# A change to a kernel

A Trainium2 kernel in Tile. Each change is traced through the code before it is run; then its result is given, and at the end why.

## The inputs

From the reference program:

~~~python
kernel_name = 'mk_recurrent_d1_jaxref_r4_cca3bb'
_drawn_inputs = setup_inputs
def setup_inputs(seed: int=0):
    np.random.seed(seed)
    _w = jnp.asarray
    def _L0_attn_setup():
        import jax, jax.numpy as jnp
        import numpy as np
        BATCH, SEQ, D_MODEL, N_HEADS, D_HEAD = (2, 512, 512, 16, 128)
        ATTN_SCALE = np.sqrt(D_HEAD).astype(np.float32)
        IGNORE = jnp.float32(-100000.0)
        key = jax.random.key(seed)
        ks = jax.random.split(key, 5)
        init = 1.0 / np.sqrt(D_MODEL)
        return {'x': jax.random.normal(ks[0], (BATCH, SEQ, D_MODEL), jnp.float32), 'W_Q': jax.random.normal(ks[1], (N_HEADS, D_MODEL, D_HEAD), jnp.float32) * init, 'W_K': jax.random.normal(ks[2], (N_HEADS, D_MODEL, D_HEAD), jnp.float32) * init, 'W_V': jax.random.normal(ks[3], (N_HEADS, D_MODEL, D_HEAD), jnp.float32) * init, 'W_O': jax.random.normal(ks[4], (N_HEADS, D_HEAD, D_MODEL), jnp.float32) * init, 'b_Q': jnp.zeros((N_HEADS, D_HEAD), jnp.float32), 'b_K': jnp.zeros((N_HEADS, D_HEAD), jnp.float32), 'b_V': jnp.zeros((N_HEADS, D_HEAD), jnp.float32), 'b_O': jnp.zeros((D_MODEL,), jnp.float32)}
    _L0_attn_in = _L0_attn_setup()
    def _L0_ffn_setup():
        import jax, jax.numpy as jnp
        import numpy as np
        HIDDEN = 512
        INTER = 1408
        B, S = (2, 512)
        def _ternary(key, shape):
            return jax.random.randint(key, shape, -1, 2).astype(jnp.float32)
        key = jax.random.key(seed)
        ks = jax.random.split(key, 7)
        x = jax.random.normal(ks[0], (B, S, HIDDEN), dtype=jnp.float32)
        gate_w = _ternary(ks[1], (INTER, HIDDEN))
        up_w = _ternary(ks[2], (INTER, HIDDEN))
        down_w = _ternary(ks[3], (HIDDEN, INTER))
        gate_s = jax.random.uniform(ks[4], (INTER,), minval=0.01, maxval=0.1, dtype=jnp.float32)
        up_s = jax.random.uniform(ks[5], (INTER,), minval=0.01, maxval=0.1, dtype=jnp.float32)
        down_s = jax.random.uniform(ks[6], (HIDDEN,), minval=0.01, maxval=0.1, dtype=jnp.float32)
        return {'x': x, 'gate_w': gate_w, 'up_w': up_w, 'down_w': down_w, 'gate_s': gate_s, 'up_s': up_s, 'down_s': down_s}
    _L0_ffn_in = _L0_ffn_setup()
    _d = {'L0_attn_x': _L0_attn_in['x'], 'L0_attn_W_Q': _L0_attn_in['W_Q'], 'L0_attn_W_K': _L0_attn_in['W_K'], 'L0_attn_W_V': _L0_attn_in['W_V'], 'L0_attn_W_O': _L0_attn_in['W_O'], 'L0_attn_b_Q': _L0_attn_in['b_Q'], 'L0_attn_b_K': _L0_attn_in['b_K'], 'L0_attn_b_V': _L0_attn_in['b_V'], 'L0_attn_b_O': _L0_attn_in['b_O'], 'L0_ffn_gate_w': _L0_ffn_in['gate_w'], 'L0_ffn_up_w': _L0_ffn_in['up_w'], 'L0_ffn_down_w': _L0_ffn_in['down_w'], 'L0_ffn_gate_s': _L0_ffn_in['gate_s'], 'L0_ffn_up_s': _L0_ffn_in['up_s'], 'L0_ffn_down_s': _L0_ffn_in['down_s']}
    _x0 = _d['L0_attn_x']
    _d['L0_attn_x'] = jax.random.normal(jax.random.fold_in(jax.random.key(seed), 1), (4, 512, 512), dtype=_x0.dtype)
    del _x0
    return _d
def setup_inputs(seed=0):
    import zlib
    import numpy as np
    out = dict(_drawn_inputs(seed))
    spreads = {'L0_attn_b_Q': (0.0, 0.315),
     'L0_attn_b_K': (0.0, 0.8),
     'L0_attn_b_V': (0.0, 0.1),
     'L0_attn_b_O': (0.0, 0.1)}
    factors = {}
    for name, (base, spread) in spreads.items():
        noise = np.random.default_rng([zlib.crc32(name.encode()), seed]).standard_normal(out[name].shape)
        drawn = base * np.exp(spread * noise) if base else spread * noise
        out[name] = jnp.asarray(drawn.astype(out[name].dtype))
    for name, factor in factors.items():
        out[name] = (out[name] * factor).astype(out[name].dtype)
    return out
~~~

## The kernel

This version passes the check below.

~~~python
import math
from contextlib import ExitStack
import concourse.bass as bass
import concourse.tile as tile
from concourse import mybir
from concourse.bass import ts
from concourse.masks import make_causal_mask, make_identity
from concourse._compat import with_exitstack
F32 = mybir.dt.float32
F32R = mybir.dt.float32r
I32 = mybir.dt.int32
AF = mybir.ActivationFunctionType
ALU = mybir.AluOpType
AX = mybir.AxisListType
PSUM = bass.MemoryType.PSUM
P = 128
HG = 2
IGNORE = -100000.0
EPS = 1e-5
BIG = 3.0e38
WARM = 20
LINGER = 8
LOW_BITS = (1 << 12) - 1
class Split:
    def __init__(self, hi, lo):
        self.hi, self.lo = hi, lo
    def __getitem__(self, at):
        return Split(self.hi[at], self.lo[at])
    @property
    def hi32(self):
        return self.hi.bitcast(F32)
@with_exitstack
def kernel_body(
    ctx: ExitStack,
    tc: tile.TileContext,
    x: bass.AP,
    w_q: bass.AP,
    w_k: bass.AP,
    w_v: bass.AP,
    w_o: bass.AP,
    consts: bass.AP,
    b_o: bass.AP,
    gate_w: bass.AP,
    up_w: bass.AP,
    down_w: bass.AP,
    down_s: bass.AP,
    out: bass.AP,
):
    nc = tc.nc
    B, S, D = x.shape
    H, E = w_o.shape[0], w_o.shape[1]
    NF = gate_w.shape[0]
    ND = D // P
    NT = S // P
    NG = H // HG
    SCALE = 1.0 / math.sqrt(E)
    const = ctx.enter_context(tc.tile_pool(name="const", bufs=1))
    keep = ctx.enter_context(tc.tile_pool(name="keep", bufs=1))
    dram = ctx.enter_context(tc.tile_pool(name="dram", bufs=1, space=bass.MemoryType.DRAM))
    xnT = [
        Split(
            keep.tile([P, ND, S], F32R, name=f"xh{b}", tag=f"xh{b}"),
            keep.tile([P, ND, S], F32R, name=f"xl{b}", tag=f"xl{b}"),
        )
        for b in range(B)
    ]
    acc_d = [
        [dram.tile([P, D], F32, name=f"acc{b}_{t}", tag=f"acc{b}_{t}") for t in range(NT)]
        for b in range(B)
    ]
    def mm3(ps, a, b, first, last):
        nc.tensor.matmul(ps, a.hi, b.lo, start=first, stop=False)
        nc.tensor.matmul(ps, a.hi, b.hi, start=False, stop=False)
        nc.tensor.matmul(ps, a.lo, b.hi, start=False, stop=last)
    def mm3_all(ps, pairs):
        todo = [
            (getattr(a, i), getattr(b, k))
            for i, k in (("hi", "hi"), ("lo", "hi"), ("hi", "lo"))
            for a, b in pairs
        ]
        for n, (l, r) in enumerate(todo):
            nc.tensor.matmul(ps, l, r, start=n == 0, stop=n == len(todo) - 1)
            if side:
                side.pop(0)()
    side = []
    with ExitStack() as at:
        lnp = at.enter_context(tc.tile_pool(name="lnp", bufs=NT))
        small = at.enter_context(tc.tile_pool(name="small", bufs=8))
        rawp = at.enter_context(tc.tile_pool(name="rawp", bufs=4))
        wqkp = at.enter_context(tc.tile_pool(name="wqkp", bufs=2))
        wvop = at.enter_context(tc.tile_pool(name="wvop", bufs=1))
        qkp = at.enter_context(tc.tile_pool(name="qkp", bufs=1))
        vp = at.enter_context(tc.tile_pool(name="vp", bufs=2 * NT))
        pp = at.enter_context(tc.tile_pool(name="pp", bufs=1))
        zp = at.enter_context(tc.tile_pool(name="zp", bufs=HG + 1))
        ap = at.enter_context(tc.tile_pool(name="ap", bufs=4))
        ps_st = at.enter_context(tc.tile_pool(name="ps_st", bufs=3, space=PSUM))
        ps_mm = at.enter_context(tc.tile_pool(name="ps_mm", bufs=5, space=PSUM))
        x_in = {}
        def load_x(b, t):
            xt = lnp.tile([P, D], F32, name="xt", tag="xt")
            nc.sync.dma_start(out=xt, in_=x[b, ts(t, P), :])
            x_in[b, t] = xt
        ident = const.tile([P, P], F32, name="ident")
        mask = const.tile([P, S], F32, name="mask")
        eps = const.tile([P, 1], F32, name="eps")
        def load_const(src, shape, name):
            t = const.tile(shape, F32, name=name)
            nc.gpsimd.dma_start(out=t, in_=src)
            return t
        load_on = [nc.sync]
        def stage(src, name):
            r = rawp.tile([P, D], F32, name=name, tag="raw")
            load_on[0].dma_start(out=r, in_=src)
            return r
        def split_w(dst, raw, on=nc.gpsimd):
            nc.scalar.copy(dst.hi, raw)
            on.tensor_tensor(dst.lo, raw, dst.hi32, ALU.subtract)
        def flat(s):
            return Split(s.hi.rearrange("p c e -> p (c e)"), s.lo.rearrange("p c e -> p (c e)"))
        def weight(pool, shape, name, tag):
            return Split(
                pool.tile(shape, F32R, name=name + "h", tag=tag + "h"),
                pool.tile(shape, F32R, name=name + "l", tag=tag + "l"),
            )
        wq, wk, wv, wo = {}, {}, {}, {}
        pending = []
        def split_pending(n, on=nc.gpsimd):
            for due, dst, raw in [p for p in pending if p[0] <= n]:
                split_w(dst, raw, on)
            pending[:] = [p for p in pending if p[0] > n]
        def prepare(due, dst, src, name):
            pending.append((due, dst, stage(src, name)))
        def prepare_qk(h, due, due_k=None):
            for d, src, n, when in ((wq, w_q, "wq", due), (wk, w_k, "wk", due_k or due)):
                d[h] = weight(wqkp, [P, ND, E], f"{n}{h}", n)
                prepare(when, flat(d[h]), src[h].rearrange("p c e -> p (c e)"), f"{n}r{h}")
        def prepare_v(g, due):
            wv[g] = weight(wvop, [P, ND, HG * E], f"wv{g}", "wv")
            half = ND // 2
            for i in range(2):
                c = slice(i * half, (i + 1) * half)
                src = w_v[g][:, c, :].rearrange("p c e -> p (c e)")
                prepare(due, flat(wv[g][:, c, :]), src, f"wvr{g}_{i}")
        def prepare_o(g, due):
            wo[g] = weight(wvop, [P, HG, D], f"wo{g}", "wo")
            for i in range(HG):
                prepare(due, wo[g][:, i, :], w_o[g * HG + i], f"wor{g}_{i}")
        xn_of, lo_of = {}, {}
        mv_of, ln_of = {}, {}
        def ln_stats(b, tt):
            mv = small.tile([P, len(tt), 2], F32, name="mv")
            for k, t in enumerate(tt):
                st = small.tile([P, 6], F32, name="st")
                nc.vector.bn_stats(out=st, in_=x_in[b, t])
                nc.vector.bn_aggr(out=mv[:, k, :], in_=st)
            mv_of[b, tuple(tt)] = mv
        def ln_sd(b, tt):
            mv = mv_of.pop((b, tuple(tt)))
            sd = small.tile([P, len(tt)], F32, name="sd")
            nc.scalar.activation(sd, mv[:, :, 1], AF.Sqrt, bias=eps)
            for k, t in enumerate(tt):
                ln_of[b, t] = mv[:, k, :], sd[:, k : k + 1]
        def table(func):
            nc.scalar.activation(small.tile([P, 1], F32, name="junk"), eps, func)
        def warm_up(n=WARM):
            junk = ps_st.tile([P, NT, P], F32, name="warm", tag="st")
            for k in range(n):
                nc.tensor.transpose(junk[:, k % NT, :], ident, ident)
        def ln_normalize(b, t):
            xt = x_in.pop((b, t))
            mv, sd = ln_of.pop((b, t))
            rstd = small.tile([P, 1], F32, name="rstd")
            nc.vector.reciprocal(rstd, sd)
            xn = lnp.tile([P, D], F32, name="xn")
            nc.vector.tensor_scalar(xn, xt, mv[:, 0:1], rstd, ALU.subtract, ALU.mult)
            xn_of[b, t] = xn
        def ln_transpose(b, t):
            for step in ln_transposes(b, t):
                step()
        def ln_transposes(b, t):
            xn = xn_of.pop((b, t))
            pool, tag = ((ps_st, "st"), (ps_mm, "mm"))[t % 2]
            to = xnT[b][:, :, ts(t, P)]
            tr = []
            def step(c):
                if c == 0:
                    tr.append(pool.tile([P, ND, P], F32, name="tr", tag=tag))
                nc.tensor.transpose(tr[0][:, c, :], xn[:, ts(c, P)], ident)
                if c == ND - 1:
                    nc.scalar.copy(to.hi, tr[0])
                    lo_of[b, t] = lambda: nc.vector.tensor_tensor(
                        to.lo, tr[0], to.hi32, ALU.subtract
                    )
            return [lambda c=c: step(c) for c in range(ND)]
        def ln_low(b, t):
            lo_of.pop((b, t))()
        v_of = {}
        def project_v(g, b, t):
            ps = ps_mm.tile([P, HG * E], F32, name="psv", tag="mm")
            mm3_all(ps, [(xnT[b][:, c, ts(t, P)], wv[g][:, c, :]) for c in range(ND)])
            v = weight(vp, [P, HG * E], f"v{g}_{b}_{t}", "v")
            nc.scalar.copy(v.hi, ps)
            nc.vector.tensor_tensor(v.lo, ps, v.hi32, ALU.subtract)
            v_of.setdefault((g, b), []).append(v)
        def project(b, h, w, bias, name, parts=1):
            both = qkp.tile([P, 2, S], F32R, name=name, tag=name)
            q = Split(both[:, 0, :], both[:, 1, :])
            q.both = both
            for k in range(parts):
                at_ = ts(k, S // parts)
                ps = ps_mm.tile([P, S // parts], F32, name="ps" + name, tag="mm")
                mm3_all(ps, [(w[:, c, :], xnT[b][:, c, at_]) for c in range(ND)])
                yield
                nc.scalar.activation(q.hi[:, at_], ps, AF.Identity, bias=bias[:, h : h + 1])
                nc.vector.scalar_tensor_tensor(
                    q.lo[:, at_], ps, bias[:, h : h + 1], q.hi32[:, at_], ALU.add, ALU.subtract
                )
            yield q
        PACK = ((3,), (2,), (1, 0))
        Q = 32
        NQ = P // Q
        NS = NT * (NT + 1) // 2
        row = [t * (t + 1) // 2 * P for t in range(NT)]
        slot = [j * NT - j * (j - 1) // 2 for j in range(NT)]
        def softmax(qT, kT, between):
            p = pp.tile([P, NS * P], F32, name="p", tag="p")
            of = [p[:, row[t] : row[t] + (t + 1) * P] for t in range(NT)]
            nmax = {}
            for pack in PACK:
                sc = ps_st.tile([P, S], F32, name="sc", tag="st")
                at_ = 0
                where = {}
                for t in pack:
                    n = (t + 1) * P
                    where[t] = sc[:, at_ : at_ + n]
                    if t > 0:
                        mm3(where[t], qT[:, ts(t, P)], kT[:, :n], True, True)
                    at_ += n
                if 0 in pack:
                    two = sc[:, at_ - P : at_ + P]
                    nc.tensor.matmul(two, qT.hi[:, :P], kT.both[:, :, :P], start=True, stop=False)
                    nc.tensor.matmul(where[0], qT.lo[:, :P], kT.hi[:, :P], start=False, stop=True)
                for t in pack:
                    n = (t + 1) * P
                    add = mask[:, S - n :]
                    if t == 0:
                        add = small.tile([P, P], F32, name="add", bufs=1)
                        nc.vector.tensor_tensor(add, two[:, P:], mask[:, S - P :], ALU.add)
                    nmax[t] = small.tile([P, 1], F32, name="nmax", bufs=8)
                    nc.vector.tensor_tensor_reduce(
                        out=of[t],
                        in0=where[t],
                        in1=add,
                        scale=-SCALE,
                        scalar=BIG,
                        op0=ALU.add,
                        op1=ALU.min,
                        accum_out=nmax[t],
                    )
            for pack in PACK:
                for t in pack:
                    tot = small.tile([P, 1], F32, name="tot", bufs=8)
                    rtot = small.tile([P, 1], F32, name="rtot", bufs=8)
                    nc.scalar.activation(
                        of[t], of[t], AF.Exp, bias=nmax[t], scale=-1.0, accum_out=tot
                    )
                    nc.vector.reciprocal(rtot, tot)
                    if between:
                        between.pop(0)()
                    nc.gpsimd.tensor_scalar(of[t], of[t], rtot, 1.0, ALU.mult, ALU.mult)
            return of
        def turn_p(of):
            sq = pp.tile([P, NQ, NS, Q], F32, name="sq", tag="sq")
            for pack in PACK:
                for t in pack:
                    for j in range(0, t + 1, 2):
                        n = min(2, t + 1 - j)
                        s0 = slot[j] + t - j
                        step = slot[j + 1] + t - j - 1 - s0 if n > 1 else 1
                        src = of[t][:, j * P : (j + n) * P]
                        dst = sq[:, :, s0 : s0 + (n - 1) * step + 1 : step, :]
                        nc.vector.transpose(
                            dst.rearrange("p a s i -> p s a i"),
                            src.rearrange("p (s a i) -> p s a i", s=n, i=Q),
                        )
            by_query = dram.tile([NQ, Q, NQ, NS * Q], F32, name="turn", tag="turn", bufs=2)
            nc.sync.dma_start(
                out=by_query.rearrange("b j a s -> (b j) (a s)"),
                in_=sq.rearrange("p a s i -> p (a s i)"),
            )
            raw = pp.tile([P, NQ, NS * Q], F32, name="ptr", tag="ptr", bufs=2)
            for a in range(NQ):
                nc.sync.dma_start(
                    out=raw[ts(a, Q)], in_=by_query[:, :, a, :].rearrange("b j s -> j b s")
                )
            return raw
        def p_split():
            both = pp.tile([P, 2, NS, P], F32R, name="pt", tag="pt")
            pt = Split(both[:, 0], both[:, 1])
            pt.both = both
            return pt
        def split_p(raw, shared):
            pt = p_split()
            half = NQ // 2
            for k in range(0, NQ, half):
                src = raw[:, k : k + half].rearrange("p b (s i) -> p b s i", i=Q)
                def dst(part):
                    return part[:, :, k * Q : (k + half) * Q].rearrange(
                        "p s (b i) -> p b s i", i=Q
                    )
                nc.scalar.copy(dst(pt.hi), src)
                on = nc.gpsimd if shared and k == 0 else nc.vector
                on.tensor_tensor(dst(pt.lo), src, dst(pt.hi32), ALU.subtract)
            return pt
        def transpose_p(of):
            pt = p_split()
            pairs = [(j, t) for j in range(NT) for t in range(j, NT)]
            for s0 in range(0, NS, NT):
                n = min(NT, NS - s0)
                tr = ps_st.tile([P, n, P], F32, name="trp", tag="st")
                for k in range(n):
                    j, t = pairs[s0 + k]
                    nc.tensor.transpose(tr[:, k, :], of[t][:, ts(j, P)], ident)
                to = pt[:, s0 : s0 + n, :]
                nc.scalar.copy(to.hi, tr)
                nc.vector.tensor_tensor(to.lo, tr, to.hi32, ALU.subtract)
            return pt
        def attend(h, pt, vs, joined):
            z = ps_mm.tile([P, NT, P], F32, name="z", tag="mm")
            last = NT - 1
            e = ts(h % HG, E)
            s_ = slot[last]
            todo = []
            for part, other in (("hi", "hi"), ("lo", "hi"), ("hi", "lo")):
                for j in range(last) if joined else (0, last, *range(1, last)):
                    v = getattr(vs[j], part)[:, e]
                    p_ = getattr(pt, other)[:, slot[j] : slot[j] + NT - j, :]
                    todo.append((z[:, j:, :], v, p_))
            for k, (o, v, p_) in enumerate(todo):
                nc.tensor.matmul(o, v, p_, start=k == 0, stop=k == len(todo) - 1)
            if joined:
                z2 = ps_mm.tile([P, 2, P], F32, name="z2", tag="mm")
                nc.tensor.matmul(z2, vs[last].hi[:, e], pt.both[:, :, s_, :], start=True, stop=False)
                nc.tensor.matmul(
                    z2[:, 0], vs[last].lo[:, e], pt.hi[:, s_, :], start=False, stop=True
                )
            zT = weight(zp, [P, NT, P], f"z{h}", "z")
            bias = bv_sb[:, h : h + 1]
            def leave(at_, src):
                nc.scalar.activation(zT.hi[:, at_], src, AF.Identity, bias=bias)
                nc.vector.scalar_tensor_tensor(
                    zT.lo[:, at_], src, bias, zT.hi32[:, at_], ALU.add, ALU.subtract
                )
            if not joined:
                leave(slice(0, NT), z)
                return zT
            leave(slice(0, last), z[:, :last])
            rest = small.tile([P, 2, P], F32, name="rest", bufs=1)
            nc.scalar.copy(rest, z2)
            nc.vector.tensor_tensor(rest[:, 0], rest[:, 0], rest[:, 1], ALU.add)
            nc.vector.tensor_tensor(rest[:, 1], z[:, last], rest[:, 0], ALU.add)
            leave(last, rest[:, 1])
            return zT
        acc_in = {}
        def load_acc(g, b, t, a=None):
            if g > 0:
                if a is None:
                    a = ap.tile([P, D], F32, name="a", tag="a")
                nc.scalar.dma_start(out=a, in_=acc_d[b][t])
                acc_in[b, t] = a
        def project_out(g, b, t, zTs):
            ps = ps_mm.tile([P, D], F32, name="pso", tag="mm")
            for i in range(HG):
                mm3(ps, zTs[i][:, t, :], wo[g][:, i, :], i == 0, i == HG - 1)
            if g == 0:
                a = ap.tile([P, D], F32, name="a", tag="a")
                nc.vector.tensor_tensor(a, ps, bo_bc, ALU.add)
            else:
                a = acc_in.pop((b, t))
                nc.vector.tensor_tensor(a, ps, a, ALU.add)
            nc.sync.dma_start(out=acc_d[b][t], in_=a)
        def small_const():
            t = const.tile([P, 3 * H + 2 * NF], F32, name="consts")
            nc.scalar.dma_start(out=t, in_=consts)
            parts, at_ = [], 0
            for n in (H, H, H, NF, NF):
                parts.append(t[:, at_ : at_ + n])
                at_ += n
            return parts
        n_ffn = 3 * NF
        bits = const.tile([P, D], I32, name="bits")
        looks, looking = list(range(n_ffn)), []
        def load_look():
            if looks:
                k = looks.pop(0)
                src = (gate_w, up_w, down_w)[k % 3][k // 3]
                if k % 3 < 2:
                    src = src.rearrange("p c i -> p (c i)")
                raw = lnp.tile([P, D], F32, name=f"look{k}", tag="xt")
                nc.scalar.dma_start(out=raw, in_=src)
                looking.append(raw)
        def look():
            if looking:
                raw = looking.pop(0)
                nc.vector.tensor_tensor(bits, bits, raw.bitcast(I32), ALU.bitwise_or)
        def low_bits():
            nc.vector.tensor_single_scalar(bits, bits, LOW_BITS, ALU.bitwise_and)
            low = const.tile([P, 1], F32, name="low")
            nc.vector.tensor_reduce(low, bits, AX.X, ALU.max)
            return low
        def any_of(low):
            tot = ps_mm.tile([1, 1], F32, name="lows", tag="mm")
            nc.tensor.matmul(tot, low, ones, start=True, stop=True)
            got = const.tile([1, 1], I32, name="inexact")
            nc.vector.tensor_copy(got, tot)
            return got
        with tc.manual_schedule():
            nc.gpsimd.memset(eps, EPS)
            load_x(0, 0)
            load_x(0, 1)
            prepare_qk(0, -4, -3)
            load_x(0, 2)
            load_x(0, 3)
            prepare_v(0, -2)
            bq_sb, bk_sb, bv_sb, gs_sb, us_sb = small_const()
            table(AF.Sqrt)
            make_identity(nc, ident)
            warm_up()
            nc.gpsimd.memset(bits, 0)
            ones = const.tile([P, 1], F32, name="ones")
            nc.gpsimd.memset(ones, 1.0)
            nc.gpsimd.memset(mask, 0.0)
            make_causal_mask(nc, mask[:, S - P :], mask_val=IGNORE / SCALE)
            for t in range(2):
                ln_stats(0, [t])
                ln_sd(0, [t])
            ln_normalize(0, 0)
            ln_normalize(0, 1)
            split_pending(-4)
            ln_transpose(0, 0)
            ln_transpose(0, 1)
            split_pending(-3)
            ln_stats(0, [2, 3])
            ln_low(0, 0)
            ln_low(0, 1)
            ln_sd(0, [2, 3])
            table(AF.Exp)
            ln_normalize(0, 2)
            ln_normalize(0, 3)
            split_pending(-2, nc.vector)
            prepare_qk(1, -1)
            q_of = project(0, 0, wq[0], bq_sb, "q", 2)
            k_of = project(0, 0, wk[0], bk_sb, "k", 2)
            next(q_of)
            next(k_of)
            ln_transpose(0, 2)
            ln_transpose(0, 3)
            ln_low(0, 2)
            ln_low(0, 3)
            project_v(0, 0, 0)
            next(q_of)
            next(k_of)
            qT = next(q_of)
            kT = next(k_of)
            split_pending(-1)
            for t in range(NT):
                load_x(1, t)
            bo_bc = load_const(b_o.broadcast_to([P, D]), [P, D], "bo_bc")
            ds_bc = load_const(down_s.broadcast_to([P, D]), [P, D], "ds_bc")
            load_on[0] = nc.scalar
            heads = [(g, b, i) for g in range(NG) for b in range(B) for i in range(HG)]
            zs = {}
            inexact, before, raw = None, None, None
            def attend_last(before, pt):
                g, b, i = before
                joined = B * HG < heads.index(before) < len(heads) - 3
                zs.setdefault((g, b), []).append(attend(g * HG + i, pt, v_of[g, b], joined))
            for n, (g, b, i) in enumerate(heads):
                h = g * HG + i
                nxt = heads[n + 1] if n + 1 < len(heads) else None
                gb = g * B + b
                prev = divmod(gb - 1, B) if gb > 0 else None
                ln_next = g == 0 and i == 0 and b + 1 < B
                ln_b = None
                if g == 0 and (b, i) == (0, 0):
                    ln_b = 1
                if g == 0 and i == HG - 1 and b + 2 < B:
                    ln_b = b + 2
                def fill(ks):
                    for t in ks:
                        if i == 0 and not (n == 0 and t == 0):
                            project_v(g, b, t)
                        if i == HG - 1 and prev is not None:
                            project_out(*prev, t, zs[prev])
                early = n < HG * HG or nxt is None
                if n == 1:
                    pt = split_p(raw, B * HG < n < len(heads) - 2)
                norms = [lambda t=t: ln_normalize(b + 1, t) for t in range(NT)] if ln_next else []
                of = softmax(qT, kT, norms if n > 0 else [])
                if n > 1 and early:
                    pt = split_p(raw, B * HG < n < len(heads) - 2)
                look()
                half = NT // 2 if nxt is not None else NT - 1
                fill(range(0, half))
                if nxt is not None:
                    raw_next = turn_p(of)
                if not early:
                    pt = split_p(raw, B * HG < n < len(heads) - 2)
                split_pending(n)
                if prev is not None:
                    cut = NT // 2 if n + HG < len(heads) else NT - 1
                    for t in range(cut) if i == 0 else range(cut, NT):
                        load_acc(*prev, t)
                if nxt is None:
                    for k, tag in enumerate(("wvh", "wvl")):
                        two = wvop.tile([P, 2, D], F32, name=f"a_last{k}", tag=tag)
                        for t in range(2):
                            load_acc(g, b, 2 * k + t, two[:, t, :])
                per_g = B * HG
                if (b, i) == (0, HG - 1):
                    prepare_o(g, n + 1)
                if g + 1 < NG:
                    if (b, i) == (1, HG - 1):
                        prepare_qk((g + 1) * HG, (g + 1) * per_g - 2)
                    if (b, i) == (2, HG - 1):
                        prepare_v(g + 1, (g + 1) * per_g - 1)
                    if (b, i) == (B - 1, 0):
                        prepare_qk((g + 1) * HG + 1, (g + 1) * per_g - 1)
                if g > 0:
                    load_look()
                if nxt is not None:
                    if ln_b is not None and n != 1:
                        ln_stats(ln_b, range(NT))
                    nh = nxt[0] * HG + nxt[2]
                    *_, qT = project(nxt[1], nh, wq[nh], bq_sb, "q")
                    if n == 0:
                        ln_sd(ln_b, range(NT))
                        table(AF.Exp)
                    while norms:
                        norms.pop(0)()
                if nxt is not None:
                    *_, kT = project(nxt[1], nh, wk[nh], bk_sb, "k")
                    raw = raw_next
                if before is not None:
                    attend_last(before, pt)
                if n == 1:
                    ln_stats(ln_b, range(NT))
                if ln_b is not None and n > 0:
                    ln_sd(ln_b, range(NT))
                    table(AF.Exp)
                if ln_next:
                    for t in range(NT):
                        side.extend(ln_transposes(b + 1, t))
                        side.append(lambda t=t: ln_low(b + 1, t))
                    fill(range(half, NT))
                    while side:
                        side.pop(0)()
                    if b + 2 < B:
                        for t in range(NT):
                            load_x(b + 2, t)
                if nxt is None:
                    pt = transpose_p(of)
                if not ln_next:
                    fill(range(half, NT))
                before = g, b, i
                if n == len(heads) - 4:
                    assert not looks and not looking
                    low = low_bits()
                if n == len(heads) - 3:
                    inexact = any_of(low)
            last = (NG - 1, B - 1)
            zs[last].append(attend(H - 1, pt, v_of[last], False))
            for t in range(NT):
                project_out(*last, t, zs[last])
            warm_up(LINGER)
    def ffn(exact):
        with ExitStack() as ff:
            fraw = None if exact else ff.enter_context(tc.tile_pool(name="fraw", bufs=2))
            fw = ff.enter_context(tc.tile_pool(name="fw", bufs=6 if exact else 2))
            wdp = ff.enter_context(tc.tile_pool(name="wdp", bufs=1))
            hp = ff.enter_context(tc.tile_pool(name="hp", bufs=NF + 1))
            fp = ff.enter_context(tc.tile_pool(name="fp", bufs=2))
            fa = ff.enter_context(tc.tile_pool(name="fa", bufs=NT if exact else 2))
            ps_g = ff.enter_context(tc.tile_pool(name="ps_g", bufs=2, space=PSUM))
            ps_d = ff.enter_context(tc.tile_pool(name="ps_d", bufs=2, space=PSUM))
            def fsplit(pool, shape, name, tag):
                return Split(
                    pool.tile(shape, F32R, name=name + "h", tag=tag + "h"),
                    pool.tile(shape, F32R, name=name + "l", tag=tag + "l"),
                )
            def fweight(pool, src, name, tag):
                hi = pool.tile([P, D], F32R, name=name + "h", tag=tag + "h")
                if exact:
                    nc.gpsimd.dma_start(out=hi, in_=src)
                    return Split(hi, None)
                lo = pool.tile([P, D], F32R, name=name + "l", tag=tag + "l")
                raw = fraw.tile([P, D], F32, name="r" + name, tag="fraw")
                nc.sync.dma_start(out=raw, in_=src)
                nc.scalar.copy(hi, raw)
                nc.vector.tensor_tensor(lo, raw, hi.bitcast(F32), ALU.subtract)
                return Split(hi, lo)
            def mm(ps, acts, w, weights_stay, first, last):
                pairs = [(acts.lo, w.hi), (acts.hi, w.hi)]
                if not exact:
                    pairs.append((acts.hi, w.lo))
                for k, (a, b) in enumerate(pairs):
                    l, r = (b, a) if weights_stay else (a, b)
                    nc.tensor.matmul(
                        ps, l, r, start=first and k == 0, stop=last and k == len(pairs) - 1
                    )
            wd, hid = {}, {}
            def gate_up(b, f):
                ps = {}
                ws = {}
                for n, src in (("g", gate_w), ("u", up_w)):
                    ws[n] = fweight(fw, src[f].rearrange("p c i -> p (c i)"), f"w{n}{f}", "w" + n)
                if b == 0 and f >= NF // 2:
                    for k in range(2 * (f - NF // 2), min(NF, 2 * (f - NF // 2 + 1))):
                        wd[k] = fweight(wdp, down_w[k], f"wd{k}", f"wd{k}")
                for n in "gu":
                    ps[n] = ps_g.tile([P, S], F32, name="p" + n, tag="p" + n)
                    w = Split(ws[n].hi.rearrange("p (c i) -> p c i", i=P),
                              None if exact else ws[n].lo.rearrange("p (c i) -> p c i", i=P))
                    for c in range(ND):
                        mm(ps[n], xnT[b][:, c, :],
                           Split(w.hi[:, c, :], None if exact else w.lo[:, c, :]),
                           True, c == 0, c == ND - 1)
                sg = fp.tile([P, S], F32, name="sg")
                nc.scalar.activation(sg, ps["g"], AF.Silu, scale=gs_sb[:, f : f + 1])
                hd = fp.tile([P, S], F32, name="hd")
                nc.vector.scalar_tensor_tensor(
                    hd, ps["u"], us_sb[:, f : f + 1], sg, ALU.mult, ALU.mult
                )
                s = fsplit(hp, [P, S], f"h{f}", "h")
                nc.scalar.copy(s.hi, hd)
                nc.vector.tensor_tensor(s.lo, hd, s.hi32, ALU.subtract)
                hid.setdefault(b, []).append(s)
            tail_in = {}
            def load_tail(b, tt):
                for t in tt:
                    a = fa.tile([P, D], F32, name="fa")
                    nc.sync.dma_start(out=a, in_=acc_d[b][t])
                    xt = fa.tile([P, D], F32, name="fx")
                    nc.sync.dma_start(out=xt, in_=x[b, ts(t, P), :])
                    tail_in[b, t] = a, xt
            def down(b, t, parts=1):
                if not exact:
                    load_tail(b, [t])
                a, xt = tail_in.pop((b, t))
                o = fp.tile([P, D], F32, name="o")
                for k in range(parts):
                    c = ts(k, D // parts)
                    pd = ps_d.tile([P, D // parts], F32, name="pd")
                    for f in range(NF):
                        w = Split(wd[f].hi[:, c], None if exact else wd[f].lo[:, c])
                        mm(pd, hid[b][f][:, ts(t, P)], w, False, f == 0, f == NF - 1)
                    nc.vector.tensor_tensor(o[:, c], pd, ds_bc[:, c], ALU.mult)
                    nc.scalar.activation(o[:, c], o[:, c], AF.Silu)
                    nc.vector.tensor_tensor(o[:, c], o[:, c], a[:, c], ALU.mult)
                    nc.vector.tensor_tensor(o[:, c], o[:, c], xt[:, c], ALU.add)
                    nc.sync.dma_start(out=out[b, ts(t, P), c], in_=o[:, c])
            with tc.manual_schedule():
                for b in range(B):
                    for f in range(NF):
                        gate_up(b, f)
                        if f == 0 and b > 0:
                            for t in range(NT):
                                down(b - 1, t)
                    if exact:
                        load_tail(b, range(NT))
                for t in range(NT):
                    down(B - 1, t, 2 if t == NT - 1 else 1)
    flag = nc.values_load(inexact, min_val=0, max_val=P * LOW_BITS)
    with tc.If(flag == 0) as cond:
        ffn(True)
    with cond.Else():
        ffn(False)
def kernel(**inputs):
    import numpy as np
    import concourse.bacc as bacc
    from concourse.bass_utils import run_bass_kernel_spmd
    a = {k: np.asarray(v) for k, v in inputs.items()}
    x = a["L0_attn_x"]
    H, D, E = a["L0_attn_W_Q"].shape
    F = a["L0_ffn_gate_w"].shape[0]
    ND, NF = D // P, F // P
    def by_head(w):
        return w.reshape(H, ND, P, E).transpose(0, 2, 1, 3)
    def by_chunk(w):
        return w.reshape(NF, P, ND, P).transpose(0, 3, 2, 1)
    laid = {
        "x": x,
        "w_q": by_head(a["L0_attn_W_Q"]),
        "w_k": by_head(a["L0_attn_W_K"]),
        "w_v": a["L0_attn_W_V"]
        .reshape(H // HG, HG, ND, P, E)
        .transpose(0, 3, 2, 1, 4)
        .reshape(H // HG, P, ND, HG * E),
        "w_o": a["L0_attn_W_O"],
        "consts": np.concatenate(
            [
                a["L0_attn_b_Q"].T,
                a["L0_attn_b_K"].T,
                a["L0_attn_b_V"].T,
                a["L0_ffn_gate_s"].reshape(NF, P).T,
                a["L0_ffn_up_s"].reshape(NF, P).T,
            ],
            axis=1,
        ),
        "b_o": a["L0_attn_b_O"].reshape(1, D),
        "gate_w": by_chunk(a["L0_ffn_gate_w"]),
        "up_w": by_chunk(a["L0_ffn_up_w"]),
        "down_w": a["L0_ffn_down_w"].T.reshape(NF, P, D),
        "down_s": a["L0_ffn_down_s"].reshape(1, D),
    }
    nc = bacc.Bacc("TRN2", target_bir_lowering=False, num_devices=1)
    arrays, args = {}, []
    for name, v in laid.items():
        v = np.ascontiguousarray(v)
        arrays[f"in_{name}"] = v
        args.append(
            nc.dram_tensor(f"in_{name}", v.shape, mybir.dt.from_np(v.dtype), kind="ExternalInput").ap()
        )
    args.append(nc.dram_tensor("out_0", x.shape, F32, kind="ExternalOutput").ap())
    with tile.TileContext(nc) as tc:
        kernel_body(tc, *args)
    r = run_bass_kernel_spmd(nc, [arrays], core_ids=[0])
    return r.results[0]["out_0"]
~~~

## The check

Each version is built for the chip and then run in the instruction-level simulator with its race detector on. The run must end, and the outputs must be finite and agree with the reference within bounds. A version can fail by a data race, a semaphore race, a deadlock, NaN or inf, wrong values, a read of memory that it has not written, or a refusal by the build. The simulator fills memory that was never written with NaN and refuses most reads of bytes that still belong to an earlier tile. Tile gives a tile its slot at its first write; tiles of one tag take their slots in the order in which the code first writes them, while other ready work may be reordered; a deadlock over slots is found when the kernel is built. The race detector takes semaphore waits and drains, with what follows from them, as order. Queue order serves between TensorE's matmuls and transposes, except in the row-tile case below; on another engine it does not order a compute instruction's write after an earlier compute instruction's read, whatever the distance. It also counts as data races, when nothing orders them, two engines on one PSUM bank and 32-partition quadrant, reads included; two matmuls from different row tiles of one tiling mode into one bank and quadrant; and two Pool instructions in which different Q7 cores both read or both write the same 16 partitions, the cores being counted from each operand's start partition. A wait on an engine's compute instruction covers its earlier compute instructions. Most reads of SBUF or PSUM bytes last written under another tensor's name are refused, padding included.

## Change 1, to the kernel above

~~~diff
--- before.py
+++ after.py
@@ -113,9 +113,9 @@
             r = rawp.tile([P, D], F32, name=name, tag="raw")
             load_on[0].dma_start(out=r, in_=src)
             return r
-        def split_w(dst, raw, on=nc.gpsimd):
+        def split_w(dst, raw):
             nc.scalar.copy(dst.hi, raw)
-            on.tensor_tensor(dst.lo, raw, dst.hi32, ALU.subtract)
+            return lambda on: on.tensor_tensor(dst.lo, raw, dst.hi32, ALU.subtract)
         def flat(s):
             return Split(s.hi.rearrange("p c e -> p (c e)"), s.lo.rearrange("p c e -> p (c e)"))
         def weight(pool, shape, name, tag):
@@ -126,9 +126,13 @@
         wq, wk, wv, wo = {}, {}, {}, {}
         pending = []
         def split_pending(n, on=nc.gpsimd):
+            lows = []
             for due, dst, raw in [p for p in pending if p[0] <= n]:
-                split_w(dst, raw, on)
+                lows.append(split_w(dst, raw))
+                if on is not None:
+                    lows[-1](on)
             pending[:] = [p for p in pending if p[0] > n]
+            return lows
         def prepare(due, dst, src, name):
             pending.append((due, dst, stage(src, name)))
         def prepare_qk(h, due, due_k=None):
@@ -148,13 +152,18 @@
                 prepare(due, wo[g][:, i, :], w_o[g * HG + i], f"wor{g}_{i}")
         xn_of, lo_of = {}, {}
         mv_of, ln_of = {}, {}
-        def ln_stats(b, tt):
-            mv = small.tile([P, len(tt), 2], F32, name="mv")
-            for k, t in enumerate(tt):
+        def ln_stats(b, tt, only=None, mv=None):
+            todo = list(enumerate(tt))
+            if only is not None:
+                todo = todo[:only] if mv is None else todo[only:]
+            if mv is None:
+                mv = small.tile([P, len(tt), 2], F32, name="mv")
+            for k, t in todo:
                 st = small.tile([P, 6], F32, name="st")
                 nc.vector.bn_stats(out=st, in_=x_in[b, t])
                 nc.vector.bn_aggr(out=mv[:, k, :], in_=st)
             mv_of[b, tuple(tt)] = mv
+            return mv
         def ln_sd(b, tt):
             mv = mv_of.pop((b, tuple(tt)))
             sd = small.tile([P, len(tt)], F32, name="sd")
@@ -235,7 +244,7 @@
                     n = (t + 1) * P
                     where[t] = sc[:, at_ : at_ + n]
                     if t > 0:
-                        mm3(where[t], qT[:, ts(t, P)], kT[:, :n], True, True)
+                        mm3_all(where[t], [(qT[:, ts(t, P)], kT[:, :n])])
                     at_ += n
                 if 0 in pack:
                     two = sc[:, at_ - P : at_ + P]
@@ -266,7 +275,7 @@
                         of[t], of[t], AF.Exp, bias=nmax[t], scale=-1.0, accum_out=tot
                     )
                     nc.vector.reciprocal(rtot, tot)
-                    if between:
+                    if len(between) > NT // 2:
                         between.pop(0)()
                     nc.gpsimd.tensor_scalar(of[t], of[t], rtot, 1.0, ALU.mult, ALU.mult)
             return of
@@ -441,14 +450,17 @@
             ln_transpose(0, 0)
             ln_transpose(0, 1)
             split_pending(-3)
-            ln_stats(0, [2, 3])
+            wv_lows = split_pending(-2, None)
+            mv = ln_stats(0, [2, 3], 1)
             ln_low(0, 0)
             ln_low(0, 1)
+            ln_stats(0, [2, 3], 1, mv)
             ln_sd(0, [2, 3])
             table(AF.Exp)
             ln_normalize(0, 2)
             ln_normalize(0, 3)
-            split_pending(-2, nc.vector)
+            for low in wv_lows:
+                low(nc.vector)
             prepare_qk(1, -1)
             q_of = project(0, 0, wq[0], bq_sb, "q", 2)
             k_of = project(0, 0, wk[0], bk_sb, "k", 2)
@@ -466,6 +478,7 @@
             split_pending(-1)
             for t in range(NT):
                 load_x(1, t)
+            mv = ln_stats(1, range(NT), 1)
             bo_bc = load_const(b_o.broadcast_to([P, D]), [P, D], "bo_bc")
             ds_bc = load_const(down_s.broadcast_to([P, D]), [P, D], "ds_bc")
             load_on[0] = nc.scalar
@@ -500,6 +513,9 @@
                 of = softmax(qT, kT, norms if n > 0 else [])
                 if n > 1 and early:
                     pt = split_p(raw, B * HG < n < len(heads) - 2)
+                if n > 0:
+                    while norms:
+                        norms.pop(0)()
                 look()
                 half = NT // 2 if nxt is not None else NT - 1
                 fill(range(0, half))
@@ -507,7 +523,8 @@
                     raw_next = turn_p(of)
                 if not early:
                     pt = split_p(raw, B * HG < n < len(heads) - 2)
-                split_pending(n)
+                if n != HG + 1:
+                    split_pending(n)
                 if prev is not None:
                     cut = NT // 2 if n + HG < len(heads) else NT - 1
                     for t in range(cut) if i == 0 else range(cut, NT):
@@ -519,7 +536,7 @@
                             load_acc(g, b, 2 * k + t, two[:, t, :])
                 per_g = B * HG
                 if (b, i) == (0, HG - 1):
-                    prepare_o(g, n + 1)
+                    prepare_o(g, n + 1 if g > 0 else n + 2)
                 if g + 1 < NG:
                     if (b, i) == (1, HG - 1):
                         prepare_qk((g + 1) * HG, (g + 1) * per_g - 2)
@@ -530,7 +547,9 @@
                 if g > 0:
                     load_look()
                 if nxt is not None:
-                    if ln_b is not None and n != 1:
+                    if n == 0:
+                        ln_stats(ln_b, range(NT), 1, mv)
+                    elif ln_b is not None and n != 1:
                         ln_stats(ln_b, range(NT))
                     nh = nxt[0] * HG + nxt[2]
                     *_, qT = project(nxt[1], nh, wq[nh], bq_sb, "q")
@@ -550,10 +569,12 @@
                     ln_sd(ln_b, range(NT))
                     table(AF.Exp)
                 if ln_next:
+                    side.extend([lambda: None] * (2 * ND))
                     for t in range(NT):
                         side.extend(ln_transposes(b + 1, t))
                         side.append(lambda t=t: ln_low(b + 1, t))
                     fill(range(half, NT))
+                    split_pending(n)
                     while side:
                         side.pop(0)()
                     if b + 2 < B:
~~~

### Trace

1. Hunks in order.
 - `split_w`: drops `on`, does the ACT copy into `dst.hi`, returns a closure for `dst.lo`.
 - `split_pending`: collects closures, runs them unless `on is None`, returns the list.
 - `ln_stats`: new `only` and `mv` allow two calls on one `mv` tile (pool `small`, tags `mv`, `st`).
 - `softmax`: score matmuls for t > 0 go through `mm3_all` (PSUM tag `st`).
 - `between` pops only while more than NT//2 = 2 entries are left.
 - Prologue: the wv high parts are copied earlier, the low parts later on DVE; the statistics of x tiles 2 and 3 are halved around `ln_low`.
 - `ln_stats(1, range(NT), 1)` before the head loop, the rest at n == 0.
 - The remaining norms are drained after `split_p`.
 - The main `split_pending(n)` is skipped when n == HG + 1.
 - `prepare_o` gets due `n + 2` in group 0.
 - The `ln_next` block gets 16 no-op side steps (2 * ND = 8 entries, ND = 4) and its own `split_pending(n)`.
 Correction of that count: D = 512 gives ND = 4, so the list grows by 8 no-ops.

2. `split_w` closures. Each call has its own `dst` and `raw`, so the lambda binds the right pair. With the default `on=nc.gpsimd`, `lows[-1](on)` runs directly after the copy, as before. The closure reads `dst.hi32`, written by that copy. Closed by `lows[-1](on)`.

3. Prologue wv. Staged raws are wq0, wk0 and two halves of wv: four tiles in `rawp` with bufs=4. `split_pending(-2, None)` writes both `wv` high halves on ACT and removes them from `pending`. Is any raw slot reclaimed before the low parts read it? The next `raw` tiles come from `prepare_qk(1, -1)`, written after `for low in wv_lows: low(nc.vector)`. Who reads wv first? `project_v(0, 0, 0)`, later still. The operands are SBUF only, legal on DVE. Closes.

4. Prologue statistics. `ln_stats(0, [2, 3], 1)` allocates `mv`, takes `todo[:1]`, and writes `mv[:, 0, :]`. The second call takes `todo[1:]`, whose entry is `(1, 3)`, and writes `mv[:, 1, :]`. `ln_sd(0, [2, 3])` pops key `(0, (2, 3))` and reads `mv[:, :, 1]`, both columns written. Closes.

5. Batch 1 statistics. Before the loop, x_in[1, 0] exists through `load_x(1, t)`, and `mv[:, 0, :]` is written. At n = 0, `ln_b` is 1 and the outer `mv` is still that tile, because the other `mv` names are locals of the helper functions. The call writes columns 1 to 3. Then `ln_sd(ln_b, range(NT))` reads all four. At n = 1 the separate branch `if n == 1: ln_stats(ln_b, range(NT))` serves batch 2 with a fresh tile. At most a few `mv` tiles live in 8 slots. Closes.

6. Scores through `mm3_all`. For one pair, `todo` is (hi,hi), (lo,hi), (hi,lo), start on the first and stop on the third. Does `side` pop something inside softmax? `while side: side.pop(0)()` empties it in every `ln_next` block, and nothing extends it elsewhere, so no. In pack (1, 0), t = 1 fills columns 0 to 255 and finishes before `two` (columns 256 to 511) starts. The PSUM page of the Trainium skill says a first matmul clears the written bits of the bank and leaves the data, so the t = 1 scores survive. Closes.

7. Norms. At n = 2, four norms for batch 2 enter softmax. The four rows t = 3, 2, 1, 0 meet lengths 4, 3, 2, 2, so two are popped. The other two go in `while norms` after `split_p`. `ln_of[2, t]` was set at the end of n = 1. The `xn` tiles are read in the `ln_next` block of the same iteration. At n = 0 the list is untouched until `ln_sd` has run. Closes.

8. Side no-ops. The 8 lambdas return None when called; the transposes begin later, and the remaining ones run in `while side`. `project_v` in `fill` reads `xnT[b]`, not `xnT[b + 1]`, so their lateness has no reader. Closes.

9. Output weights, group 0. With B = 4 and HG = 2 the heads run n = 0 (0,0,0), 1 (0,0,1), 2 (0,1,0), 3 (0,1,1), 4 (0,2,0). At n = 1, `(b, i) == (0, HG - 1)` holds and `prepare_o(g, n + 1 if g > 0 else n + 2)` queues two entries with due 3. When are they split?
 - n = 2, main: `split_pending(2)` takes due <= 2, so not these.
 - n = 2, `ln_next` (g 0, i 0, b + 1 = 2 < 4): `split_pending(n)` again has n = 2, so not these.
 - n = 3, main: `if n != HG + 1` is 3 != 3, false; nothing is split.
 - n = 3, `ln_next`: i is 1, so the block does not run.
 - n = 4, main: `split_pending(4)` takes them at last.

10. Who reads `wo[0]` first? At n = 3, gb = 1, `prev = divmod(0, 4)` = (0, 0), and i == HG - 1. `fill(range(0, half))` with half = 2 calls `project_out(0, 0, t, zs[0, 0])` for t = 0 and 1, and the later `fill(range(half, NT))` for t = 2 and 3. `zs[0, 0]` holds both heads: `attend_last` ran for head 0 at n = 1 and head 1 at n = 2. So `mm3(ps, zTs[i][:, t, :], wo[g][:, i, :], ...)` reads `wo[0].hi` and `wo[0].lo` at n = 3.

11. Has anything else written those tiles? Their only writers are the `split_w` copy and subtract of these entries. The tags `woh` and `wol` are first used by group 0. The passing code had due n + 1 = 2 and split them at n = 2; the change moves the split to n = 4. `prepare_o` only stages `raw` tiles by DMA, it does not write `wo`. The fault is in the code order itself, so no scheduling choice can put the write first.

12. Later groups. For g = 1, `prepare_o` at n = 9 has due 10, and the main `split_pending(10)` takes it before n = 11 reads it. The skip touches n = 3 only, and of the entries queued then only the `wo` ones are due by 3. Staged raws at n = 3 are two from `wo` plus two from `prepare_qk(2, 6)`, four in four slots, so no slot cycle arises.

13. Forecast. The prologue, statistics, scores and norms all close. The one fault is `project_out` at n = 3 reading `wo[0]` before its first write at n = 4, certain on every schedule. The tile has no written bytes, and under Tile's rule no slot, at that read. A read of unwritten memory is the expected failure; NaN in the accumulator would only be its consequence.

Verdict before the run: it reads memory that it has not written, or goes out of bounds (chance of passing: 3 in 100).

### Result

The version read memory that it had not written, or went out of bounds.

~~~text
RuntimeError: Attempt to read data for sbuf tensor wo0l_643 (id: 131) accessed memory that's uninitialized
~~~

## Trying a fix

Steps 9 to 11 found it. `wo0l` is `wo[0].lo`, the first `wo` operand that `mm3` takes at n = 3; 643 and 131 only identify the tensor. The `ln_next` split at n = 2 must accept due 3, which keeps the postponement behind `fill`.

~~~diff
--- before.py
+++ after.py
@@ -575,5 +575,5 @@
                         side.append(lambda t=t: ln_low(b + 1, t))
                     fill(range(half, NT))
-                    split_pending(n)
+                    split_pending(n + 1)
                     while side:
                         side.pop(0)()
~~~

At n = 2 the `ln_next` block now splits both `wo[0]` entries, before `project_out` reads them at n = 3. At n = 0 and n = 4 nothing with due 1 or 5 is pending, so no other split moves. The two raw tiles are released before `prepare_qk(2, 6)` stages more. No tile or byte is added. The remaining risk is a fault elsewhere in the change that the early stop hid. Chance of passing: 91 in 100.

The patched version passed the check.

The run confirms that splitting both entries at n = 2 cures the missing write; the patched version was not run on a chip. The low parts, on Pool, stand behind `fill(range(half, NT))`, and the rest of the change is kept as written. The skip at `n != HG + 1` now holds back nothing. "Must accept due 3" is too strong: by the code, `prepare_o(g, n + 1)` would also do, splitting at n = 2's main call, ahead of that `fill`.

## Why change 1 failed

The rule comes from the check's statement: bytes read must have been written. Before the change, due `n + 1` and the main split at n = 2 put that write one iteration ahead of the first `project_out`.

A chip would meet the fault too: by program order the matmuls would take whatever bytes lay in SBUF there as weights (not run).

The trace in hindsight. The forecast was right, by the real cause. Steps 9 and 10 decided it.

One false number: step 1 says "16 no-op side steps"; `2 * ND` with ND = 4 gives 8, which the same step corrects. Recounting the norms (two popped, two drained), the columns 256 to 511, and the four raws at n = 3 gives the trace's figures.

Step 13's "no slot" rests on Tile's rule; the message reports only uninitialized bytes. Step 9 left unsaid that `fill(range(0, half))` stands ahead of the main split, so the skip at n = 3 is not needed for the fault.

The patched version keeps every other part the trace closed, which supports those closings in the simulator.

To carry over. When a change delays a queued preparation by a due number or skips one drain, list every drain by iteration and its place inside the iteration, and compare it with the first consumer, which here stands ahead of the main drain in the same iteration.
